# A change to a kernel

A Trainium2 kernel in raw Bass. Each change is traced through the code before it is run; then its result is given, and at the end why.

## The inputs

From the reference program:

~~~python
kernel_name = 'mk_gnn_preln_d4_gnn_r16_3c1c4b'
~~~

The reference program's inputs, by name, type and shape:

~~~text
x: float32 [3125, 128]
src: int32 [100000]
dst: int32 [100000]
edge_type_16: int32 [100000]
edge_weight: float32 [100000]
L0_gnn_W1: float32 [128, 128]
L0_gnn_a_src1: float32 [4, 32]
L0_gnn_a_dst1: float32 [4, 32]
L0_gnn_b1: float32 [128]
L0_gnn_W2: float32 [128, 128]
L0_gnn_a_src2: float32 [4, 32]
L0_gnn_a_dst2: float32 [4, 32]
L0_gnn_b2: float32 [128]
L1_gnn_weights: float32 [4, 128, 128]
L2_gnn_Wself1: float32 [128, 128]
L2_gnn_Wneigh1: float32 [128, 128]
L2_gnn_b1: float32 [128]
L2_gnn_Wself2: float32 [128, 128]
L2_gnn_Wneigh2: float32 [128, 128]
L2_gnn_b2: float32 [128]
L2_gnn_Wself3: float32 [128, 128]
L2_gnn_Wneigh3: float32 [128, 128]
L2_gnn_b3: float32 [128]
L2_gnn_Wskip1: float32 [128, 128]
L2_gnn_Wskip2: float32 [128, 128]
L2_gnn_g1: float32 [128]
L2_gnn_beta1: float32 [128]
L2_gnn_g2: float32 [128]
L2_gnn_beta2: float32 [128]
L2_gnn_g3: float32 [128]
L2_gnn_beta3: float32 [128]
L2_gnn_a1: float32 []
L2_gnn_a2: float32 []
L2_gnn_a3: float32 []
L3_gnn_edge_emb_W: float32 [16, 32]
L3_gnn_msg_W: float32 [128, 160]
L3_gnn_msg_b: float32 [128]
L3_gnn_upd_W: float32 [128, 128]
L3_gnn_upd_b: float32 [128]
L3_gnn_ln_g: float32 [128]
L3_gnn_ln_b: float32 [128]
~~~

## The kernel

This version passes the check below. Parts that the changes do not touch are left out, as marked.

~~~python
from contextlib import ExitStack
import concourse.bass as bass
from concourse import mybir
F32 = mybir.dt.float32
BF16 = mybir.dt.bfloat16
I32 = mybir.dt.int32
ALU = mybir.AluOpType
ACT = mybir.ActivationFunctionType
AX = mybir.AxisListType
N = 3125
D = 128
E = 100000
HEADS = 4
HC = D // HEADS
TYPES = 16
TP = 128
NT = 25
CH = 7
CW = 448
NP = CH * CW
TL = NP - (NT - 1) * TP
XL = N - (NT - 1) * TP
TS = N // NT
EC = 784
# ... lines 25 to 31 stand in the diff
class Order:
    def __init__(self, eng, sem):
        self.eng, self.sem, self.n, self.off = eng, sem, 0, 0
# ... lines 35 to 38 left out
    def add(self, ins):
# ... lines 40 to 43 left out
def sweep(eng, n, body):
    def at(t):
# ... lines 46 to 53 left out
def steps(eng, g, body, order=None, ordered=0, slots=2):
    turns = EC // g // slots
    for i in range(slots):
        body(i, i, i < 2)
    start = order.n if order else 0
    with eng.Fori(1, turns) as i:
        for u in range(slots):
            if order:
                order.off = (i - 1) * (slots * ordered)
            body(i * slots + u, u, False)
    if order:
        assert order.n == start + slots * ordered
        order.n, order.off = start + slots * ordered * (turns - 1), 0
def group(i, g):
    return slice(g * i, g * i + g) if isinstance(i, int) else bass.ds(i * g, g)
class EdgeSteps:
    def __init__(self, g, areas, dt, upto, ones, loaded, rows, eq_done, summed, targets, copied, added):
        self.g, self.upto, self.ones = g, upto, ones
        self.loaded, self.rows, self.eq_done, self.summed = loaded, rows, eq_done, summed
        self.targets, self.copied, self.added = targets, copied, added
        n, d = g * g * TP, g * TP
        size = n + 2 * d
        self.words = size if dt == F32 else (size + 1) // 2
        self.eq, self.diagonal, self.eqd = [], [], []
        for a in areas:
            a = a[:, 0:self.words] if dt == F32 else a[:, 0:self.words].bitcast(dt)
            self.eq.append(a[:, 0:n].rearrange("p (b n) -> p b n", b=g))
            self.diagonal.append(a[:, 0:n + d].rearrange("p (b n) -> p b n", b=g)[:, :, 0:TP])
            self.eqd.append(a[:, n + d:n + 2 * d].rearrange("p (b n) -> p b n", b=g))
def graph_layers(nc, x, src, dst, etype, eweight, W1, as1, ad1, b1, W2, as2, ad2, b2, LW,
# ... lines 84 to 86 left out
    with ExitStack() as ctx:
        def sb(name, shape, dt=F32):
            return ctx.enter_context(nc.sbuf_tensor(name, shape, dt))
        sems = {}
        def S(name):
            if name not in sems:
                sems[name] = ctx.enter_context(nc.semaphore(name))
            return sems[name]
        count_d = nc.dram_tensor("edge_count", [NP * NP + JUNK, 1], F32).ap()
# ... lines 96 to 103 stand in the diff
        X, Dinv, H, Sf, Df, P0, P1, P2, P3 = (arr(k) for k in range(9))
        seg = fm[0:TP, 5 * NP:9 * NP].rearrange("p (h n) -> p h n", h=HEADS)
        tiles = sb("tiles", [128, 3 * NP])
        A = [tiles[0:TP, s * NP:(s + 1) * NP] for s in range(3)]
        NM = sb("node_major", [TP, NT, D])
        hs = sb("stationary_tile", [TP, 3, D])
        edges = sb("edges", [TP, 3, EC], I32)
        srcI, dstI, typeI = (edges[:, k, :] for k in range(3))
# ... lines 112 to 121 left out
        def col(name):
            if name not in col_at:
                col_at[name] = len(col_at)
                assert len(col_at) <= 64
            return cols[:, col_at[name]:col_at[name] + 1]
        s8 = sb("s8", [TP, NT * HEADS])
        s2 = sb("s2", [TP, NT * HEADS])
        s1 = sb("s1", [TP, NT * HEADS])
# ... lines 130 to 137 stand in the diff
              for s in range(3)]
        smaxD = tiles[0:TP, 0:NT * D]
        accs = tiles[:, 8256:8256 + 2 * CW].rearrange("p (g n) -> p g n", g=2)
# ... lines 141 to 147 stand in the diff
        upto_b = sb("upto_b", [TP, TP], BF16)
        ones_b = sb("ones_b", [TP, 2], BF16)
# ... lines 150 to 159 stand in the diff
        jk = sb("junk_step", [TP, 2, GB])
# ... lines 161 to 176 stand in the diff
        SIN = [H, Df, Sf]
        NM_ATT, NM_V, NM_S, NM_MSG, NM_LAST = [1, 2], [3, 4, 5], [6, 7, 8], 9, 10
        SEG_ALL = [HEADS * NT * (k + 1) + 3 * HEADS for k in range(2)]
        BIG = ctx.enter_context(nc.psum_tensor("BIG", [128, CH, 512], F32))
# ... lines 181 to 186 stand in the diff
        ROWS = [(k, h) for k in range(2) for h in range(HEADS)]
        ROWS_AT = {0: ROWS[0:2], 22: ROWS[2:5], 23: ROWS[5:8]}
        def ch(a):
# ... lines 190 to 204 left out
        for n, _ in loads:
            mat(n)
        asel, adel, selA, selB, denA, denB = (mat(n) for n in ("asel", "adel", "selA", "selB", "denA", "denB"))
        pick = sb("pick", [128, HEADS, TP])
        weT = sb("weT", [32, D])
        type_part = sb("type_part", [TYPES, D])
# ... lines 211 to 214 left out
        def _(sp):
            full = (NT - 1) * TP
            sp.dma_start(NM[:, 0:NT - 1, :], x[0:full, :].rearrange("(t p) n -> p t n", p=TP)).then_inc(S("x_loaded"), 16)
            sp.dma_start(NM[0:XL, NT - 1, :], x[full:, :]).then_inc(S("x_loaded"), 16)
            sp.wait_ge(S("zero_tile"), 1)
            for m, flat, sem in ((count_m, count_d, "count_cleared"), (weight_m, weight_d, "weight_cleared")):
                with sp.Fori(0, NT - 1) as t:
# ... lines 222 to 230 stand in the diff
                        sp.wait_ge(S("seg_step"), t * HEADS + (HEADS * NT * k + HEADS))
                    else:
                        sp.wait_ge(S("tile_free"), t + (NT * (k - 2) + 1))
                    n = rows_of(t)
                    sp.dma_start(A[s][0:n, :], matrix[bass.ds(t * TP, TP), :] if not isinstance(t, int)
                                 else matrix[t * TP:t * TP + n, :]).then_inc(S(f"tile_in{s}"), 16)
                sweep(sp, k, body)
            def attention(layer):
                for q in range(CH):
                    base = 25 * (CH * layer + q)
                    def body(t, s, turn):
                        sp.wait_ge(S("w_made"), t + (base + 1))
                        n = rows_of(t)
                        rows_t = bass.ds(t * TP, TP) if not isinstance(t, int) else slice(t * TP, t * TP + n)
# ... lines 245 to 251 stand in the diff
                if layer:
                    sp.wait_ge(S("attended"), 1 * CH)
                stream(count_m, k)
                k += 1
                sp.wait_ge(S("seg_step"), SEG_ALL[layer])
                attention(layer)
            sp.wait_ge(S("attended"), 2 * CH)
            sp.wait_ge(S("weights_added"), 16 * EC)
            for j in range(3):
                stream(weight_m, k)
                k += 1
# ... lines 263 to 275 stand in the diff
        @block.gpsimd
        def _(pool):
            o = Order(pool, S("pool_order"))
            o(nc.gpsimd.memset(A[0], 0.0))
            pool.nop().then_inc(S("zero_tile"), 1)
# ... lines 281 to 285 left out
            pool.nop().then_inc(S("pads_made"), 1)
# ... lines 287 to 297 left out
            o(nc.gpsimd.affine_select(out=ident, in_=ident, compare_op=ALU.not_equal, fill=1.0,
                                      base=0, pattern=[[-1, 128]], channel_multiplier=1))
            o(nc.gpsimd.affine_select(out=upto[:, :], in_=upto[:, :], compare_op=ALU.is_ge, fill=0.0, base=0,
                                      pattern=[[1, TP]], channel_multiplier=-1))
# ... lines 302 to 307 left out
            for g, (sel, den) in enumerate(((selA, denA), (selB, denB))):
                for e in range(2):
                    f = slice(64 * g + HC * e, 64 * g + HC * e + HC)
# ... lines 311 to 317 stand in the diff
                pool.wait_ge(S("edge_targets"), i + 1)
                pool.wait_ge(S("edge_sums"), i + 1)
                if not (first and s == 0):
                    pool.wait_ge(S("counts_added"), i * (16 * GB))
                pool.nop(nofuse=True)
                for a in range(GB):
                    nc.gpsimd.indirect_dma_start(
                        out=count_d, out_offset=bass.IndirectOffsetOnAxis(ap=idx[:, s, a:a + 1], axis=0),
                        in_=vs[:, s, a, 3:4], in_offset=None, bounds_check=NP * NP + JUNK - 1,
                        compute_op=ALU.add).then_inc(S("counts_added"), 16)
            steps(pool, GB, scatter)
            pool.wait_ge(S("counts_added"), 16 * EC)
            pool.nop().then_inc(S("count_done"), 1)
            pool.wait_ge(S("weight_cleared"), 16 * (NT + 1))
            def scatter_weights(i, s, first):
                o(nc.gpsimd.tensor_copy(wvs[:, s, :], wsum[:, group(i, GB)]))
                o(nc.gpsimd.tensor_copy(wis[:, s, :], widx[:, group(i, GB)]))
                if not (first and s == 0):
                    pool.wait_ge(S("weights_added"), i * (16 * GB))
                pool.nop(nofuse=True)
                for a in range(GB):
                    nc.gpsimd.indirect_dma_start(
                        out=weight_d, out_offset=bass.IndirectOffsetOnAxis(ap=wis[:, s, a:a + 1], axis=0),
# ... lines 341 to 378 stand in the diff
            pe.nop().then_inc(S("hp_free"), 3)
            def mm(out_ap, lhsT, rhs, start=True, stop=True):
                return nc.tensor.matmul(out_ap, lhsT, rhs, start=start, stop=stop)
            def product(terms, ready, done, by_chunk=None):
                for sem, v in ready:
                    pe.wait_ge(S(sem), v)
                for b in range(CH):
                    if by_chunk:
                        pe.wait_ge(S(by_chunk[0]), by_chunk[1] + b + 1)
                    for j, (w, a) in enumerate(terms):
                        last = mm(big[:, b, :], w, chunk(a, b), j == 0, j == len(terms) - 1)
                    last.then_inc(S(done), 1)
# ... lines 391 to 393 left out
            def to_node_major(a, ready, strided=False):
                for sem, v in ready:
                    pe.wait_ge(S(sem), v)
                for t in range(NT):
                    n = TS if strided else rows_of(t)
                    nodes = slice(t, N, NT) if strided else slice(t * TP, t * TP + n)
                    last = nc.tensor.transpose(bigT[0:n, t, :], a[:, nodes], ident)
                last.then_inc(S("turned"), 1)
            def to_feature_major(ready):
                for sem, v in ready:
                    pe.wait_ge(S(sem), v)
                for t in range(NT):
                    n = TP if t < NT - 1 else XL
                    last = nc.tensor.transpose(BIG[:, t // 4, (t % 4) * TP:(t % 4) * TP + n], NM[0:n, t, :], ident[0:n, 0:n])
                last.then_inc(S("fm_turned"), 1)
            def key_rows(i, s, e):
                pe.wait_ge(S(e.loaded), i + 1)
                for a in range(e.g):
                    last = nc.tensor.transpose(turned_keys[s][:, a, :],
                                               ks[:, s, a:a + 1].to_broadcast([TP, TP]), ident[0:TP, 0:TP])
                last.then_inc(S(e.rows), 1)
            def count_equal(i, s, first, e):
                pe.wait_ge(S(e.eq_done), i * (e.g + 1) + (e.g + 1))
                if not first:
                    pe.wait_ge(S(e.copied), i - 1)
                    pe.wait_ge(S(e.targets), i - 1)
                for a in range(e.g):
                    mm(counted[s][:, a:a + 1], e.eqd[s][:, a, :], e.ones)
            def sum_values(s, e, value, width):
                for a in range(e.g):
                    for b in range(a + 1):
                        last = mm(BIG[0:TP, 4 + s, a * width:(a + 1) * width], e.eq[s][:, b, a * TP:(a + 1) * TP],
                                  value(b), b == 0, b == a)
                last.then_inc(S(e.summed), 1)
            def edge_results_read(e):
                n = EC // e.g
                pe.wait_ge(S(e.targets), n)
                pe.wait_ge(S(e.copied), n)
                pe.wait_ge(S(e.eq_done), (e.g + 1) * (n + 1))
            def aggregate(j):
                k = 2 + j
                def body(t, s, turn):
                    pe.wait_ge(S(f"tile_in{s}"), (turn + 1) * 16)
                    pe.wait_ge(S("hs_ready"), t + (25 * j + 1))
                    first, stop = isinstance(t, int) and t == 0, isinstance(t, int) and t == NT - 1
                    n = rows_of(t)
                    for b in range(CH):
                        last = mm(big[:, b, :], hs[0:n, s, :], A[s][0:n, b * CW:(b + 1) * CW], first, stop)
# ... lines 442 to 445 left out
            for layer in range(2):
# ... lines 447 to 458 left out
                if layer == 0:
# ... lines 460 to 467 left out
                    def degree(t, s, turn):
                        pe.wait_ge(S(f"tile_in{s}"), (turn + 1) * 16)
                        first, stop = isinstance(t, int) and t == 0, isinstance(t, int) and t == NT - 1
                        n = rows_of(t)
                        for b in range(CH):
                            last = mm(big[:, b, :], ones_m[0:n, :], A[s][0:n, b * CW:(b + 1) * CW], first, stop)
# ... lines 474 to 478 left out
                for t in range(NT):
# ... lines 480 to 482 left out
                    for h in range(HEADS):
                        last = nc.tensor.transpose(BIG[0:n, t % CH, h * TP:(h + 1) * TP],
# ... lines 485 to 487 left out
                for t in range(NT):
                    n = rows_of(t)
                    last = nc.tensor.transpose(BIG[:, t // 4, (t % 4) * TP:(t % 4) * TP + n],
# ... lines 491 to 498 left out
                def place(q):
# ... lines 500 to 509 left out
                for q in range(CH):
                    base = 25 * (CH * layer + q)
                    def body(t, s, turn):
                        if isinstance(t, int) and q + 1 < CH:
                            make_rows(q + 1, ROWS_AT.get(t, []))
                        pe.wait_ge(S("hp_made"), t * 2 + (2 * base + 2))
                        pe.wait_ge(S("w_made"), t + (base + 4))
                        first, stop = isinstance(t, int) and t == 0, isinstance(t, int) and t == NT - 1
                        n = rows_of(t)
                        for h in range(HEADS):
                            g, e = h // 2, h % 2
                            last = mm(att_sum[q % 2][g], hp[s][0:n, g, e * 128:(e + 1) * 128], U[s][0:n, h, :],
                                      first and e == 0, stop and e == 1)
                        last.then_inc(S("hp_free"), 1)
# ... lines 524 to 529 left out
            nc.tensor.transpose(SM[:, 0:128], mat("msgx"), ident)
            nc.tensor.transpose(SM[:, 128:256], mat("updW"), ident)
            nc.tensor.transpose(SM[0:32, 256:384], msge[:, :], ident)
# ... lines 533 to 538 stand in the diff
            product([(mat(f"LW{k}"), V[k]) for k in range(4)], [("v_ready", 4)], "lanczos_out")
            layer_norm(2)
            pe.wait_ge(S("w_copied"), 1)
            mm(SM[0:TYPES, 0:D], embT[:, :], weT[:, :], True, False)
            mm(SM[0:TYPES, 0:D], ones_m[0:1, 0:TYPES], msgb_row[:, :], False, True).then_inc(S("types_made"), 1)
            for j in range(3):
# ... lines 545 to 549 left out
                product([(mat(f"Wself{j + 1}"), SIN[j]), (mat(f"Wneigh{j + 1}"), P0)], [], "sage_out",
                        ("sage_agg", CH * j))
                layer_norm(3 + j)
# ... lines 553 to 575 stand in the diff
        @block.scalar
        def _(act):
            o = Order(act, S("act_order"))
            A_ = nc.scalar.activation
            turned = [0]
            def copy_nm(others=0, strided=False):
# ... lines 582 to 588 left out
                act.nop().then_inc(S("nm_ready"), 1)
            def layer_norm(k):
                for b in range(CH):
                    act.wait_ge(S("ln_cen"), CH * k + b + 1)
                    A_(chunk(LN[k][3], b), chunk(LN[k][1], b), ACT.Square).then_inc(S("ln_square"), 1)
# ... lines 594 to 629 left out
            for layer in range(2):
# ... lines 631 to 636 left out
                if layer == 0:
                    act.wait_ge(S("keys_made"), 1)
                    def load_key(i, s):
                        A_(ks[:, s, :], keyF[:, group(i, GB)], ACT.Copy).then_inc(S("edge_keys"), 1)
# ... lines 641 to 688 left out
                for q in range(CH):
                    base = 25 * (CH * layer + q)
                    def body(t, s, turn):
# ... lines 692 to 697 left out
                        for h in range(HEADS):
# ... lines 699 to 701 left out
                            A_(U[s][0:n, h, :], U[s][0:n, h, :], ACT.Exp, bias=sc).then_inc(S("exp_made"), 1)
# ... lines 703 to 710 left out
                for q in range(CH):
                    A_(chunk(P3, q), chunk(P3, q), ACT.Exp, scale=-1.0).then_inc(S("att_inverse"), 1)
# ... lines 713 to 718 left out
            A_(col("t1"), col("t0"), ACT.Sqrt).then_inc(S("norm2_root"), 1)
            for j in range(3):
                copy_nm()
                copy_slots(j)
                if j == 0:
                    act.wait_ge(S("w_turned"), 1)
                    o(A_(asel, SM[:, 0:128], ACT.Copy))
                    o(A_(adel, SM[:, 128:256], ACT.Copy))
                    o(A_(weT[:, :], SM[0:32, 256:384], ACT.Copy))
                    o(A_(embT[:, :], SM[0:32, 384:384 + TYPES], ACT.Copy))
                    act.nop().then_inc(S("w_copied"), 1)
                act.wait_ge(S("norm2"), j + 2)
                A_(col("t1"), col("t0"), ACT.Sqrt).then_inc(S("norm2_root"), 1)
            layer_norm(2)
            for j in range(3):
                copy_nm()
                copy_slots(3 + j)
                if j == 0:
                    act.wait_ge(S("types_made"), 1)
                    A_(type_part[:, :], SM[0:TYPES, 0:D], ACT.Copy).then_inc(S("types_copied"), 1)
                for b in range(CH):
                    act.wait_ge(S("sage_out"), CH * j + b + 1)
                    A_(chunk(P1, b), big[:, b, :], ACT.Identity, bias=col(f"sb{j + 1}")).then_inc(S("ln_in"), 1)
# ... lines 742 to 773 stand in the diff
        def _(dve):
            v = nc.vector
            o = Order(dve, S("dve_order"))
            dve.nop().then_inc(S("seg_step"), 3 * HEADS)
            dve.nop().then_inc(S("w_made"), 3)
            def signal(name):
                dve.nop().then_inc(S(name), 1)
# ... lines 781 to 786 left out
            def layer_norm(k, relu_to=None):
                src_arr, cen, dev, _ = LN[k]
                for b in range(CH):
                    dve.wait_ge(S("ln_mean"), CH * k + b + 1)
                    v.tensor_tensor(chunk(cen, b), chunk(src_arr, b), big[:, b, :], ALU.subtract).then_inc(S("ln_cen"), 1)
                for b in range(CH):
                    dve.wait_ge(S("ln_scale"), CH * k + b + 1)
                    if relu_to is not None:
                        ins = v.scalar_tensor_tensor(chunk(relu_to, b), chunk(cen, b), 0.0, chunk(dev, b), ALU.max, ALU.mult)
                    else:
                        ins = v.tensor_tensor(chunk(cen, b), chunk(cen, b), chunk(dev, b), ALU.mult)
# ... lines 798 to 811 left out
            def edge_steps(e):
                def equal(i, s, reused):
                    dve.wait_ge(S(e.rows), i + 1)
                    if reused:
                        dve.wait_ge(S(e.summed), i - 1)
                    for b in range(e.g):
                        v.tensor_scalar(e.eq[s][:, b, b * TP:].rearrange("p (a n) -> p a n", n=TP),
                                        turned_keys[s][:, b:e.g, :], ks[:, s, b:b + 1], None,
                                        ALU.is_equal, ALU.add, accum_out=same[:, s, b:b + 1]).then_inc(S(e.eq_done), 1)
                    dve.wait_ge(S(e.eq_done), i * (e.g + 1) + e.g)
                    v.tensor_tensor(e.eqd[s], e.diagonal[s], e.upto[:, :].unsqueeze(1).to_broadcast([TP, e.g, TP]),
                                    ALU.mult).then_inc(S(e.eq_done), 1)
                def body(i, s, first):
                    equal(i + 1, 1 - s, not (first and s == 0))
                    dve.wait_ge(S(e.summed), i + 1)
                    at = group(i, e.g)
                    o(v.tensor_tensor(jk[:, s, 0:e.g], same[:, s, 0:e.g], counted[s][:, 0:e.g], ALU.subtract))
                    if e is build_s:
                        o(v.scalar_tensor_tensor(junkW[:, at], jk[:, s, 0:e.g], 1.0, junkW[:, at], ALU.min, ALU.mult))
                        o(v.tensor_tensor(widx[:, at], junkW[:, at], keyW[:, at], ALU.add))
                        dve.wait_ge(S(e.copied), i + 1)
                        o(v.tensor_reduce(wsum[:, at], vs[:, s, :, 0:3], AX.X, ALU.add))
                    o(v.scalar_tensor_tensor(jk[:, s, 0:e.g], jk[:, s, 0:e.g], 1.0, junkD[:, at], ALU.min, ALU.mult))
                    if not first:
                        dve.wait_ge(S(e.added), i * (16 * e.g) - 16 * e.g)
# ... lines 837 to 846 stand in the diff
                signal("gat_sel")
                dve.wait_ge(S("turned"), 2 * layer + 1)
                for n, t in ((TP, slice(0, NT - 1)), (TL, slice(NT - 1, NT))):
# ... lines 850 to 854 left out
                if layer == 0:
                    o(v.tensor_copy(junk_f[:, :], junk_i[:, :]))
                    dve.wait_ge(S("weights_loaded"), 16 * len(EDGE_ROWS))
                    for a in (keyF, wF):
# ... lines 859 to 868 stand in the diff
                            o(v.tensor_tensor(wF, wF, w3[:, :, k], ALU.subtract))
                    signal("keys_made")
                    edge_steps(build_s)
                    dve.wait_ge(S("edge_keys"), EC // GB + 2)
                    dve.wait_ge(S("edge_values"), EC // GB + 2)
                    dve.wait_ge(S("count_done"), 1)
                def body(t, s, turn):
                    dve.wait_ge(S("mask_made"), t + (NT * layer + 1))
                    n = rows_of(t)
                    for h in range(HEADS):
                        if isinstance(t, int) and t == 0:
                            v.tensor_scalar(seg[:, h, :], A[s], s1[:, h:h + 1], None, ALU.subtract).then_inc(S("seg_step"), 1)
# ... lines 881 to 884 left out
                        v.scalar_tensor_tensor(seg[0:n, h, :], A[s][0:n, :], sc, seg[0:n, h, :], ALU.subtract, ALU.min).then_inc(S("seg_step"), 1)
# ... lines 886 to 929 left out
                for q in range(CH):
                    n = CH * layer + q
                    base = NT * n
                    def body(t, s, turn):
# ... lines 934 to 941 left out
                        v.scalar_tensor_tensor(U[s][0:nr], U[s][0:nr], 1.0, B[s][0:nr, :].unsqueeze(1).to_broadcast([nr, HEADS, CW]),
                                               ALU.min, ALU.mult).then_inc(S("w_made"), 1)
# ... lines 944 to 950 left out
                for q in range(CH):
                    dve.wait_ge(S("att_inverse"), CH * layer + q + 1)
                    v.tensor_tensor(chunk(P1, q), chunk(P2, q), chunk(P3, q), ALU.mult).then_inc(S("att_scaled"), 1)
# ... lines 954 to 958 left out
            square_sum(H, H, "t0")
            o(v.tensor_scalar(col("t0"), col("t0"), 1e-12, None, ALU.max))
            signal("norm2")
            dve.wait_ge(S("norm2_root"), 1)
# ... lines 963 to 968 stand in the diff
                o(v.tensor_scalar(col("alpha"), col("alpha"), -1.0, None, ALU.mult))
                o(v.scalar_tensor_tensor(ch(P1), ch(V[j]), col("alpha"), big, ALU.mult, ALU.add))
                signal("agg_read")
# ... lines 972 to 980 left out
            for b in range(CH):
                dve.wait_ge(S("lanczos_out"), b + 1)
                v.scalar_tensor_tensor(chunk(X, b), big[:, b, :], 0.0, chunk(X, b), ALU.max, ALU.add).then_inc(S("ln_in"), 1)
            layer_norm(2, H)
            dve.wait_ge(S("degree_inverse"), 1)
            for j in range(3):
# ... lines 987 to 995 left out
                for b in range(CH):
                    v.tensor_tensor(chunk(P0, b), big[:, b, :], chunk(Dinv, b), ALU.mult).then_inc(S("sage_agg"), 1)
                layer_norm(3 + j)
                o(v.tensor_scalar(P2, P2, col(f"g{j + 1}"), col(f"beta{j + 1}"), ALU.mult, ALU.add))
                o(v.tensor_scalar(P3, P2, 0.0, col(f"a{j + 1}"), ALU.min, ALU.mult))
                o(v.scalar_tensor_tensor((Sf, Df, P2)[j], P2, 0.0, P3, ALU.max, ALU.add))
# ... lines 1002 to 1023 stand in the diff
            for b in range(CH):
                dve.wait_ge(S("upd_out"), b + 1)
                v.scalar_tensor_tensor(chunk(P1, b), big[:, b, :], col("updb"), chunk(H, b), ALU.add, ALU.add).then_inc(S("ln_in"), 1)
# ... lines 1027 to 1054 left out
~~~

## The check

Each version is built for the chip and then run in the instruction-level simulator with its race detector on. The run must end, and the outputs must be finite and agree with the reference within bounds. A version can fail by a data race, a semaphore race, a deadlock, NaN or inf, wrong values, a read of memory that it has not written, or a refusal by the build. The simulator fills memory that was never written with NaN and refuses most reads of bytes that still belong to an earlier tile.

## Change 1, to the kernel above

~~~diff
--- before.py
+++ after.py
@@ -25,7 +25,11 @@
 EL = E - (TP - 1) * EC
 GB, GM = 8, 2
 JUNK = GB * TP
+NCH = 808
+TURNS = NCH // (4 * GM)
+TW, TN = 112, 28
 ABSENT = 1e30
+assert TW * TN == NP and NCH % (4 * GM) == 0 and NCH >= EC + NT - 1
 assert TS * NT == N and 0 < XL <= TL <= TP and 0 < EL <= EC and EC % (2 * GB) == 0 and EC % (4 * GM) == 0 and NT == 1 + 3 * 7 + 3
 def rows_of(t):
     return TL if isinstance(t, int) and t == NT - 1 else TP
@@ -96,8 +100,8 @@
         weight_d = nc.dram_tensor("edge_weight_sum", [NP * NP + JUNK, 1], F32).ap()
         count_m = count_d[0:NP * NP, :].rearrange("(n d) o -> n (d o)", d=NP)
         weight_m = weight_d[0:NP * NP, :].rearrange("(n d) o -> n (d o)", d=NP)
-        table_d = nc.dram_tensor("message_table", [TYPES * N, D], F32).ap()
-        agg_d = nc.dram_tensor("message_sum", [NP + JUNK, D], F32).ap()
+        table_d = nc.dram_tensor("message_table", [TYPES * NP, D], F32).ap()
+        rec_d = nc.dram_tensor("sorted_edges", [TP * NCH, 2], I32).ap()
         fm = sb("feature_major", [128, 9 * NP])
         def arr(k):
             return fm[:, k * NP:(k + 1) * NP]
@@ -130,8 +134,8 @@
         smax = sb("smax", [TP, NT, HEADS])
         ident, mean_m, ones_m, block_m = mat("ident"), mat("mean"), mat("ones"), mat("block")
         zeros = sb("zeros", [TP, 512])[:, :]
-        junk_i = sb("junk_i", [TP, 2 * GB], I32)
-        junk_f = sb("junk_f", [TP, 2 * GB])
+        junk_i = sb("junk_i", [TP, GB], I32)
+        junk_f = sb("junk_f", [TP, GB])
         U = [tiles[0:TP, s * 1792:(s + 1) * 1792].rearrange("p (h n) -> p h n", h=HEADS) for s in range(3)]
         B = [tiles[0:TP, 5376 + s * CW:5376 + (s + 1) * CW] for s in range(3)]
         hp = [tiles[0:TP, 6720 + s * 512:6720 + (s + 1) * 512].rearrange("p (g n) -> p g n", g=2)
@@ -141,7 +145,6 @@
         rows = fm[0:TP, 3 * NP:3 * NP + 4 * 1792].rearrange("p (s k h n) -> p s k h n", s=2, k=2, h=HEADS)
         e0, ecp = 5 * NP, EC + 2 * GB
         keyF, junkD, wF, keyW, junkW = (fm[0:TP, e0 + k * ecp:e0 + (k + 1) * ecp] for k in range(5))
-        gidx = wF.bitcast(I32)
         e1 = e0 + 5 * ecp
         w3 = fm[0:TP, e1:e1 + 3 * ecp // 2].bitcast(BF16).rearrange("p (c k) -> p c k", k=3)
         upto = sb("upto", [TP, TP])
@@ -150,10 +153,6 @@
         build_s = EdgeSteps(GB, [fm[0:TP, e1 + 3 * ecp // 2:9 * NP], tiles[0:TP, NP:3 * NP]], BF16, upto_b,
                             ones_b[:, 0:1], "edge_keys", "edge_rows", "edge_eq", "edge_summed", "edge_targets",
                             "edge_sums", "counts_added")
-        msg_s = EdgeSteps(GM, [fm[0:TP, e1 + s * 8 * GM * TP:9 * NP] for s in range(2)], F32, upto,
-                          ones_m[0:TP, 0:1], "msg_keys", "msg_rows", "msg_eq", "msg_summed", "msg_targets",
-                          "msg_sums", "messages_added")
-        assert msg_s.words <= 8 * GM * TP
         ks = sb("key_slot", [TP, 2, GB])
         ws = sb("value_slot", [TP, 2, GB, 4], BF16)
         vs = sb("sum_slot", [TP, 2, GB, 4])
@@ -161,16 +160,27 @@
         idx = sb("target", [TP, 2, GB], I32)
         same = sb("same_key", [TP, 2, GB])
         gs = sb("gather_index", [TP, 4, GM], I32)
-        wsum = sb("weight_sums", [TP, EC])
-        widx = sb("weight_targets", [TP, EC], I32)
+        wrec = sb("weights_then_records", [TP, 2 * NCH])
+        wsum, widx = wrec[:, 0:EC], wrec[:, NCH:NCH + EC].bitcast(I32)
+        rec = wrec[:, :].bitcast(I32).rearrange("p (c k) -> p c k", k=2)
         wvs = sb("weight_slot", [TP, 2, GB])
         wis = sb("weight_target_slot", [TP, 2, GB], I32)
-        TR = fm[0:TS, 3 * NP:3 * NP + TYPES * D].rearrange("p (k n) -> p k n", k=TYPES)
-        tab = [a.rearrange("p (t n) -> p t n", t=NT)
-               for a in (tiles[0:TS, 0:NT * D], tiles[0:TS, NT * D:2 * NT * D], fm[0:TS, 9 * NP - NT * D:9 * NP])]
-        assert e1 + 16 * GM * TP <= 9 * NP - NT * D
-        msg = tiles[0:TP, 0:4 * GM * D].rearrange("p (s b n) -> p s b n", s=4, b=GM)
-        summed = tiles[0:TP, 4 * GM * D:6 * GM * D].rearrange("p (s b n) -> p s b n", s=2, b=GM)
+        place_slot = sb("place_slot", [TP, 2, GB], I32)
+        rec_slot = sb("record_slot", [TP, 2, GB, 2], I32)
+        totals, prefix, chunks, starts = (sb(f"bucket_{n}", [TP, NT]) for n in ("totals", "prefix", "chunks", "starts"))
+        chunks_i = sb("bucket_chunks_i", [TP, NT], I32)
+        tile_at = sb("tile_of_chunk", [1, NCH], I32)
+        lane_row = sb("lane_row", [TP, TP])
+        bucket, mark, count, place = (fm[0:TP, 5 * NP + k * EC:5 * NP + (k + 1) * EC] for k in range(4))
+        lane = edges[:, :, :].rearrange("p k c -> p (k c)")[:, 0:NCH].bitcast(F32)
+        TR = fm[0:TW, 3 * NP:3 * NP + TYPES * D].rearrange("p (k n) -> p k n", k=TYPES)
+        tab = [a.rearrange("p (t n) -> p t n", t=TN)
+               for a in (tiles[0:TW, 0:TN * D], tiles[0:TW, TN * D:2 * TN * D], fm[0:TW, 9 * NP - TN * D:9 * NP])]
+        msg_x = fm[0:TW, 5 * NP:5 * NP + TN * D].rearrange("p (t n) -> p t n", t=TN)
+        hot = tiles[0:TP, 2 * TN * D:2 * TN * D + 4 * GM * TP].rearrange("p (s b n) -> p s b n", s=4, b=GM)
+        m0 = 2 * TN * D + 4 * GM * TP
+        msg = tiles[0:TP, m0:m0 + 4 * GM * D].rearrange("p (s b n) -> p s b n", s=4, b=GM)
+        assert m0 + 4 * GM * D <= 3 * NP
         LN = [(X, Sf, Df, Df), (X, P2, P3, P3), (X, P2, P3, P3), (P1, P2, P3, P3), (P1, P2, P3, P3),
               (P1, P2, P3, P3), (X, P2, P3, P3), (P1, P2, P3, P3)]
         V = [H, Sf, Df, P0]
@@ -181,6 +191,7 @@
         SM = ctx.enter_context(nc.psum_tensor("SM", [128, 512], F32))
         big = BIG[:, :, 0:CW]
         bigT = BIG[:, :, :].rearrange("p b (q n) -> p (b q) n", n=128)
+        flat = BIG[:, :, :].rearrange("p b n -> p (b n)")
         turned_keys = [bigT[0:TP, 8 * s:8 * s + 8, 0:TP] for s in range(2)]
         counted = [BIG[0:TP, 6, 0:GB], SM[0:TP, 0:GB]]
         att_sum = [[BIG[:, 0, 0:CW], BIG[:, 1, 0:CW]], [BIG[:, 6, 0:CW], SM[:, 0:CW]]]
@@ -222,9 +233,7 @@
                     sp.dma_start(m[bass.ds(t * TP, TP), :], A[0]).then_inc(S(sem), 16)
                 sp.dma_start(m[full:, :], A[0][0:TL, :]).then_inc(S(sem), 16)
                 sp.dma_start(flat[NP * NP:, :].rearrange("(p o) n -> p (o n)", p=TP), A[0][:, 0:GB]).then_inc(S(sem), 16)
-            for k in range(0, NP + JUNK, TP):
-                n = min(TP, NP + JUNK - k)
-                sp.dma_start(agg_d[k:k + n, :], A[0][0:n, 0:D]).then_inc(S("sums_cleared"), 16)
+            sp.dma_start(rec_d.rearrange("(p c) k -> p (c k)", p=TP), A[0][:, 0:2 * NCH].bitcast(I32)).then_inc(S("records_cleared"), 16)
             def stream(matrix, k):
                 def body(t, s, turn):
                     if k < 2:
@@ -245,7 +254,7 @@
                         sp.dma_start(B[s][0:n, :], count_m[rows_t, q * CW:(q + 1) * CW]).then_inc(S(f"block_in{s}"), 16)
                     sweep(sp, CH * layer + q, body)
             sp.wait_ge(S("weight_cleared"), 16 * (NT + 1))
-            sp.wait_ge(S("sums_cleared"), 16 * ((NP + JUNK + TP - 1) // TP))
+            sp.wait_ge(S("records_cleared"), 16)
             sp.wait_ge(S("count_done"), 1)
             k = 0
             for layer in range(2):
@@ -263,13 +272,12 @@
             for j in range(3):
                 stream(count_m, k)
                 k += 1
+            sp.wait_ge(S("records_sorted"), 16 * EC)
+            sp.dma_start(wrec[:, :].bitcast(I32), rec_d.rearrange("(p c) k -> p (c k)", p=TP)).then_inc(S("records_loaded"), 16)
             for j in range(TYPES):
                 sp.wait_ge(S("table_made"), j + 1)
-                sp.dma_start(table_d[j * N:(j + 1) * N, :].rearrange("(p t) n -> p t n", p=TS),
+                sp.dma_start(table_d[j * NP:(j + 1) * NP, :].rearrange("(p t) n -> p t n", p=TW),
                              tab[j % 3]).then_inc(S(f"table_out{j % 3}"), 16)
-            sp.wait_ge(S("messages_done"), 1)
-            sp.dma_start(NM[:, 0:NT - 1, :], agg_d[0:full, :].rearrange("(t p) n -> p t n", p=TP)).then_inc(S("agg_loaded"), 16)
-            sp.dma_start(NM[0:XL, NT - 1, :], agg_d[full:N, :]).then_inc(S("agg_loaded"), 16)
             sp.wait_ge(S("nm_ready"), NM_LAST)
             sp.dma_start(out.rearrange("(p t) n -> p t n", p=TS), NM[0:TS, :, :]).then_inc(S("out_written"), 16)
             sp.wait_ge(S("out_written"), 16)
@@ -311,7 +319,6 @@
                     o(nc.gpsimd.tensor_copy(sel[64 * e:64 * e + HC, f], ident[64 * e:64 * e + HC, 64 * e:64 * e + HC]))
                     o(nc.gpsimd.memset(den[64 * e + HC:64 * e + HC + 1, f], 1.0))
             o(nc.gpsimd.iota(junk_i[:, 0:GB], pattern=[[TP, GB]], base=NP * NP, channel_multiplier=1))
-            o(nc.gpsimd.iota(junk_i[:, GB:2 * GB], pattern=[[TP, GB]], base=NP, channel_multiplier=1))
             pool.nop().then_inc(S("consts_made"), 1)
             pool.wait_ge(S("count_cleared"), 16 * (NT + 1))
             def scatter(i, s, first):
@@ -341,38 +348,35 @@
                         in_=wvs[:, s, a:a + 1], in_offset=None, bounds_check=NP * NP + JUNK - 1,
                         compute_op=ALU.add).then_inc(S("weights_added"), 16)
             steps(pool, GB, scatter_weights, o, 2)
-            pool.wait_ge(S("sums_cleared"), 16 * ((NP + JUNK + TP - 1) // TP))
+            pool.wait_ge(S("weights_added"), 16 * EC)
+            pool.wait_ge(S("records_cleared"), 16)
+            pool.wait_ge(S("places_made"), 1)
+            def sort_edges(i, s, first):
+                if not first:
+                    pool.wait_ge(S("records_sorted"), i * (16 * GB) - 16 * GB)
+                o(nc.gpsimd.tensor_copy(place_slot[:, s, :], dstI[:, group(i, GB)]))
+                o(nc.gpsimd.tensor_copy(rec_slot[:, s, :, :], edges[:, 0:3:2, group(i, GB)].rearrange("p k c -> p c k")))
+                for a in range(GB):
+                    nc.gpsimd.indirect_dma_start(
+                        out=rec_d, out_offset=bass.IndirectOffsetOnAxis(ap=place_slot[:, s, a:a + 1], axis=0),
+                        in_=rec_slot[:, s, a, :], in_offset=None, bounds_check=TP * NCH - 1).then_inc(S("records_sorted"), 16)
+            steps(pool, GB, sort_edges, o, 2)
             for s in range(3):
                 pool.wait_ge(S(f"table_out{s}"), 16 * ((TYPES + 2 - s) // 3))
-            def gather(i, s):
+            def gather(s):
                 for a in range(GM):
                     nc.gpsimd.indirect_dma_start(
                         out=msg[:, s, a, :], out_offset=None, in_=table_d,
                         in_offset=bass.IndirectOffsetOnAxis(ap=gs[:, s, a:a + 1], axis=0)).then_inc(S(f"gathered{s}"), 16)
-            pool.wait_ge(S("gather_index"), 2)
-            gather(0, 0)
-            gather(1, 1)
-            def messages(i, s, first):
-                pool.wait_ge(S("gather_index"), i + 3)
-                if not first:
-                    pool.wait_ge(S("msg_summed"), i - 1)
-                pool.nop(nofuse=True)
-                gather(i + 2, (s + 2) % 4)
-                pool.wait_ge(S("msg_targets"), i + 1)
-                pool.wait_ge(S("msg_sums"), i + 1)
-                if not (first and s == 0):
-                    pool.wait_ge(S("messages_added"), i * (16 * GM))
-                pool.nop(nofuse=True)
-                for a in range(GM):
-                    nc.gpsimd.indirect_dma_start(
-                        out=agg_d, out_offset=bass.IndirectOffsetOnAxis(ap=idx[:, s % 2, a:a + 1], axis=0),
-                        in_=summed[:, s % 2, a, :], in_offset=None, bounds_check=NP + JUNK - 1,
-                        compute_op=ALU.add).then_inc(S("messages_added"), 16)
-            steps(pool, GM, messages, slots=4)
-            pool.wait_ge(S("messages_added"), 16 * EC)
-            for s in range(2):
-                pool.wait_ge(S(f"gathered{s}"), 16 * GM * (EC // GM // 4 + 1))
-            pool.nop().then_inc(S("messages_done"), 1)
+            for s in range(4):
+                pool.wait_ge(S("gather_index"), s + 1)
+                gather(s)
+            with pool.Fori(1, TURNS) as i:
+                for s in range(4):
+                    pool.wait_ge(S("gather_index"), i * 4 + (s + 1))
+                    pool.wait_ge(S("messages_summed"), i * 4 + (s - 3))
+                    pool.nop(nofuse=True)
+                    gather(s)
         @block.tensor
         def _(pe):
             pe.nop().then_inc(S("tile_free"), 3)
@@ -533,6 +537,10 @@
             nc.tensor.transpose(SM[0:32, 384:384 + TYPES], emb[:, :], ident[0:TYPES, 0:TYPES]).then_inc(S("w_turned"), 1)
             for j in range(3):
                 to_node_major(V[j], [("v_ready", j + 1)])
+                if j == 0:
+                    pe.wait_ge(S("bucket_totals"), 1)
+                    mm(SM[:, 448:448 + NT], upto[:, :], totals[:, :])
+                    mm(SM[:, 480:480 + NT], ones_m, totals[:, :]).then_inc(S("bucket_sums"), 1)
                 pe.wait_ge(S("nm_ready"), NM_V[j])
                 aggregate(j)
                 pe.wait_ge(S("agg_read"), j + 1)
@@ -553,23 +561,28 @@
             layer_norm(6)
             pe.wait_ge(S("h3_ready"), 1)
             pe.wait_ge(S("types_copied"), 1)
-            for t in range(NT):
-                last = mm(bigT[0:TS, t, :], H[:, t:N:NT], asel)
+            for t in range(TN):
+                last = mm(bigT[0:TW, t, :], H[:, t:NP:TN], asel)
             last.then_inc(S("msg_x"), 1)
             pe.wait_ge(S("nm_ready"), NM_MSG)
             for k in range(TYPES):
-                last = mm(bigT[0:TS, k, :], ident[0:TYPES, k:k + 1].to_broadcast([TYPES, TS]), type_part[:, :])
+                last = mm(bigT[0:TW, k, :], ident[0:TYPES, k:k + 1].to_broadcast([TYPES, TW]), type_part[:, :])
             last.then_inc(S("msg_t"), 1)
             pe.wait_ge(S("table_types_copied"), 1)
-            key_rows(0, 0, msg_s)
-            def messages(i, s, first):
-                key_rows(i + 1, 1 - s % 2, msg_s)
-                count_equal(i, s % 2, first, msg_s)
-                pe.wait_ge(S(f"gathered{s}"), i * (4 * GM) + (16 * GM - 4 * GM * s))
-                sum_values(s % 2, msg_s, lambda b: msg[:, s, b, :], D)
-            steps(pe, GM, messages, slots=4)
-            edge_results_read(msg_s)
-            to_feature_major([("agg_loaded", 32)])
+            for b in range(CH):
+                nc.tensor.matmul(BIG[:, b, :], zeros[:, 0:D], zeros, start=True, stop=False, skip_group_check=True)
+            pe.wait_ge(S("tiles_made"), 1)
+            with pe.Fori(0, TURNS) as i:
+                _, at = nc.values_load_multi_w_load_instructions(
+                    tile_at[0:1, group(i, 4 * GM)], engines=[mybir.EngineType.PE], min_val=0, max_val=(NT - 1) * TP,
+                    skip_runtime_bounds_check_because="a count of at most 24 bucket starts, times 128")
+                for s in range(4):
+                    pe.wait_ge(S(f"gathered{s}"), i * (16 * GM) + 16 * GM)
+                    pe.wait_ge(S("lanes_made"), i * 4 + (s + 1))
+                    for a in range(GM):
+                        last = nc.tensor.matmul(flat[:, bass.ds(at[s * GM + a], TP)], msg[:, s, a, :], hot[:, s, a, :],
+                                                start=False, stop=False, skip_group_check=True)
+                    last.then_inc(S("messages_summed"), 1)
             product([(adel, P0)], [("agg_scaled", 1)], "upd_out")
             layer_norm(7)
             to_node_major(X, [("x_final", 1)], strided=True)
@@ -742,32 +755,22 @@
                 layer_norm(3 + j)
             layer_norm(6)
             act.wait_ge(S("msg_x"), 1)
-            o(A_(NM[0:TS, :, :], bigT[0:TS, 0:NT, :], ACT.Copy))
+            o(A_(msg_x, bigT[0:TW, :, :], ACT.Copy))
             act.nop().then_inc(S("nm_ready"), 1)
             act.wait_ge(S("msg_t"), 1)
-            A_(TR, bigT[0:TS, 0:TYPES, :], ACT.Copy).then_inc(S("table_types_copied"), 1)
+            A_(TR, bigT[0:TW, 0:TYPES, :], ACT.Copy).then_inc(S("table_types_copied"), 1)
             for k in range(TYPES):
                 act.wait_ge(S("table_sum"), k + 1)
                 A_(tab[k % 3], tab[k % 3], ACT.Relu).then_inc(S("table_made"), 1)
-            act.wait_ge(S("dst_made"), 1)
+            act.wait_ge(S("records_loaded"), 16)
             def index_slot(i, s):
-                A_(gs[:, s, :], gidx[:, group(i, GM)], ACT.Copy).then_inc(S("gather_index"), 1)
-            for i in range(4):
-                index_slot(i, i)
-            def load_key(i, s):
-                A_(ks[:, s, 0:GM], keyF[:, group(i, GM)], ACT.Copy).then_inc(S("msg_keys"), 1)
-            load_key(0, 0)
-            load_key(1, 1)
-            def messages(i, s, first):
-                act.wait_ge(S("msg_eq"), i * (GM + 1) + GM)
-                load_key(i + 2, s % 2)
-                act.wait_ge(S(f"gathered{s}"), i * (4 * GM) + (16 * GM - 4 * GM * s))
-                index_slot(i + 4, s)
-                act.wait_ge(S("msg_summed"), i + 1)
-                if not first:
-                    act.wait_ge(S("messages_added"), i * (16 * GM) - 16 * GM)
-                A_(summed[:, s % 2, :, :], BIG[0:TP, 4 + s % 2, 0:GM * D].rearrange("p (a n) -> p a n", a=GM), ACT.Copy).then_inc(S("msg_sums"), 1)
-            steps(act, GM, messages, slots=4)
+                A_(gs[:, s, :], rec[:, group(i, GM), 0], ACT.Copy).then_inc(S("gather_index"), 1)
+            for s in range(4):
+                index_slot(s, s)
+            with act.Fori(0, TURNS - 1) as i:
+                for s in range(4):
+                    act.wait_ge(S(f"gathered{s}"), i * (16 * GM) + 16 * GM)
+                    index_slot(i * 4 + (s + 4), s)
             layer_norm(7)
             copy_nm(strided=True)
         @block.vector
@@ -837,10 +840,53 @@
                     v.tensor_tensor(idx[:, s, 0:e.g], jk[:, s, 0:e.g], keyF[:, at], ALU.add).then_inc(S(e.targets), 1)
                 equal(0, 0, False)
                 steps(dve, e.g, body, o, 5 if e is build_s else 2)
-            def junk_steps(g, at, junk=junkD, key=keyF):
+            def junk_steps(g, junk, key):
                 for a in range(g):
                     cut = slice(a, EC, g)
-                    o(v.tensor_scalar(junk[:, cut], key[:, cut], -1.0, junk_f[:, at + a:at + a + 1], ALU.mult, ALU.add))
+                    o(v.tensor_scalar(junk[:, cut], key[:, cut], -1.0, junk_f[:, a:a + 1], ALU.mult, ALU.add))
+            def rank_edges():
+                one = ones_m[:, 0:1].to_broadcast([TP, EC])
+                mark_i = mark.bitcast(I32)
+                o(v.tensor_scalar(mark_i, dstI, 7, None, ALU.logical_shift_right))
+                o(v.tensor_copy(bucket, mark_i))
+                for b in range(NT):
+                    o(v.tensor_scalar(mark, bucket, float(b), None, ALU.is_equal, ALU.add, accum_out=totals[:, b:b + 1]))
+                signal("bucket_totals")
+                dve.wait_ge(S("bucket_sums"), 1)
+                o(v.tensor_tensor(prefix[:, :], SM[:, 448:448 + NT], totals[:, :], ALU.subtract))
+                o(v.tensor_scalar(chunks_i[:, :], SM[:, 480:480 + NT], float(TP - 1), None, ALU.add))
+                o(v.tensor_scalar(chunks_i[:, :], chunks_i[:, :], 7, None, ALU.logical_shift_right))
+                o(v.tensor_copy(chunks[:, :], chunks_i[:, :]))
+                o(v.tensor_tensor_scan(starts[:, :], ones_m[:, 0:1].to_broadcast([TP, NT]), chunks[:, :], 0.0, ALU.mult, ALU.add))
+                o(v.tensor_tensor(starts[:, :], starts[:, :], chunks[:, :], ALU.subtract))
+                o(v.scalar_tensor_tensor(prefix[:, :], starts[:, :], float(TP), prefix[:, :], ALU.mult, ALU.add))
+                o(v.tensor_scalar(prefix[:, :], prefix[:, :], -1.0, None, ALU.add))
+                for b in range(NT):
+                    o(v.tensor_scalar(mark, bucket, float(b), None, ALU.is_equal))
+                    o(v.tensor_tensor_scan(count, one, mark, prefix[:, b:b + 1], ALU.mult, ALU.add))
+                    if b == 0:
+                        o(v.tensor_tensor(place, mark, count, ALU.mult))
+                    else:
+                        o(v.tensor_tensor(mark, mark, count, ALU.mult))
+                        o(v.tensor_tensor(place, place, mark, ALU.add))
+                o(v.scalar_tensor_tensor(srcI, typeI, float(NP), srcI, ALU.mult, ALU.add))
+                o(v.scalar_tensor_tensor(typeI, bucket, -float(TP), dstI, ALU.mult, ALU.add))
+                o(v.tensor_scalar(typeI, typeI, 1.0, None, ALU.add))
+                o(v.tensor_copy(dstI, place))
+                o(v.tensor_scalar(mark_i, dstI, 7, None, ALU.logical_shift_right))
+                o(v.tensor_scalar(dstI, dstI, TP - 1, None, ALU.bitwise_and))
+                o(v.scalar_tensor_tensor(dstI, dstI, float(NCH), mark_i, ALU.mult, ALU.add))
+                signal("places_made")
+                number, tile = P0[0:1, 0:NCH], P0[0:1, NCH:2 * NCH]
+                one = ones_m[0:1, 0:1].to_broadcast([1, NCH])
+                o(v.tensor_tensor_scan(number, one, one, -1.0, ALU.mult, ALU.add))
+                o(v.tensor_scalar(tile, number, starts[0:1, 1:2], None, ALU.is_ge))
+                for b in range(2, NT):
+                    o(v.scalar_tensor_tensor(tile, number, starts[0:1, b:b + 1], tile, ALU.is_ge, ALU.add))
+                o(v.tensor_scalar(tile_at[:, :], tile, float(TP), None, ALU.mult))
+                one = ones_m[:, 0:1].to_broadcast([TP, TP])
+                o(v.tensor_tensor_scan(lane_row[:, :], one, one, 0.0, ALU.mult, ALU.add))
+                signal("tiles_made")
             for layer in range(2):
                 o(v.tensor_scalar(asel, block_m, col("as1" if layer == 0 else "as2"), None, ALU.mult))
                 o(v.tensor_scalar(adel, block_m, col("ad1" if layer == 0 else "ad2"), None, ALU.mult))
@@ -859,10 +905,10 @@
                         o(v.memset(a[:, EC:], 0.0))
                     o(v.tensor_copy(keyF[:, 0:EC], dstI))
                     o(v.scalar_tensor_tensor(keyF[:, 0:EC], srcI, float(NP), keyF[:, 0:EC], ALU.mult, ALU.add))
-                    junk_steps(GB, 0)
+                    junk_steps(GB, junkD, keyF)
                     o(v.tensor_copy(keyW[:, 0:EC], srcI))
                     o(v.scalar_tensor_tensor(keyW[:, 0:EC], dstI, float(NP), keyW[:, 0:EC], ALU.mult, ALU.add))
-                    junk_steps(GB, 0, junkW, keyW)
+                    junk_steps(GB, junkW, keyW)
                     for k in range(3):
                         o(v.tensor_copy(w3[:, :, k], wF))
                         if k < 2:
@@ -963,6 +1009,7 @@
             o(v.reciprocal(col("t2"), col("t1")))
             o(v.tensor_scalar(H, H, col("t2"), None, ALU.mult))
             signal("v_ready")
+            rank_edges()
             for j in range(3):
                 dve.wait_ge(S("tile_free"), NT * (j + 1) + 3)
                 o(v.tensor_tensor_reduce(ch(P2), big, ch(V[j]), 1.0, 0.0, ALU.mult, ALU.add, col("alpha")))
@@ -1002,22 +1049,25 @@
             add_to_x(P2)
             layer_norm(6, H)
             signal("h3_ready")
-            o(v.tensor_copy(keyF[:, 0:EC], dstI))
-            o(v.memset(keyF[:, EC:], 0.0))
-            junk_steps(GM, GB)
-            o(v.memset(gidx[:, EC:], 0))
-            o(v.scalar_tensor_tensor(gidx[:, 0:EC], typeI, float(N), srcI, ALU.mult, ALU.add))
-            signal("dst_made")
             dve.wait_ge(S("nm_ready"), NM_MSG)
             dve.wait_ge(S("table_types_copied"), 1)
             for k in range(TYPES):
                 if k >= 3:
                     dve.wait_ge(S(f"table_out{k % 3}"), 16 * (k // 3))
-                v.tensor_tensor(tab[k % 3], NM[0:TS, :, :], TR[:, k, :].unsqueeze(1).to_broadcast([TS, NT, D]),
+                v.tensor_tensor(tab[k % 3], msg_x, TR[:, k, :].unsqueeze(1).to_broadcast([TW, TN, D]),
                                 ALU.add).then_inc(S("table_sum"), 1)
-            edge_steps(msg_s)
-            dve.wait_ge(S("msg_keys"), EC // GM + 2)
-            dve.wait_ge(S("fm_turned"), 2)
+            dve.wait_ge(S("records_loaded"), 16)
+            o(v.tensor_copy(lane, rec[:, :, 1]))
+            def lanes(i, s):
+                v.tensor_tensor(hot[:, s, :, :], lane_row[:, :].unsqueeze(1).to_broadcast([TP, GM, TP]),
+                                lane[:, group(i, GM)].unsqueeze(2).to_broadcast([TP, GM, TP]), ALU.is_equal).then_inc(S("lanes_made"), 1)
+            for s in range(4):
+                lanes(s, s)
+            with dve.Fori(1, TURNS) as i:
+                for s in range(4):
+                    dve.wait_ge(S("messages_summed"), i * 4 + (s - 3))
+                    lanes(i * 4 + s, s)
+            dve.wait_ge(S("messages_summed"), 4 * TURNS)
             from_turned(ALU.mult, P0, Dinv)
             o(v.memset(P0[:, N:NP], 0.0))
             signal("agg_scaled")
~~~

### Trace

1. Hunks in order.
- Constants: NCH = 808, TURNS = 101, TW = 112, TN = 28.
- DRAM: `table_d` has 16*3136 rows. `rec_d` (128*808 rows of two int32) replaces `agg_d`.
- Layout: `junk_i`/`junk_f` halve; `gidx` and `msg_s` go; `wrec` holds wsum/widx, then records. New: `place_slot`, `rec_slot`, `totals`, `prefix`, `chunks`, `starts`, `tile_at`, `lane_row`, `hot`, `lane`, `msg_x`. `flat` views BIG's 7 banks.
- SP: clears `rec_d`, reloads it after `records_sorted`, stores the larger table.
- Pool: `sort_edges` scatters records; gathers use four slots.
- PE: two products into SM 448:473 and 480:505, 28 table products, zeroing of BIG, a loop with register offsets.
- ACT: `msg_x`, TR, index slots.
- DVE: `rank_edges`, `lanes`; the old edge steps for messages go.

2. Does NCH cover every case? There are 128*784 = 100352 records; 25 rounded-up buckets need at most floor((100352 + 25*127)/128) = 808 chunks. The assertion also needs 784+24 = 808, and 808/8 = 101 turns exactly.

3. Is the place arithmetic right? `upto` keeps column m >= partition p, so its product is an inclusive prefix over partitions; subtracting `totals` makes it exclusive. Adding 128*starts, subtracting 1, then scanning with that as initial value gives zero-based places. Place r becomes row (r & 127)*808 + (r >> 7), at most 103423, exact in fp32 and inside `rec_d`. The reload view `(p c) k -> p (c k)` puts lane on partitions and chunk on columns, which agrees.

4. Do unfilled records add anything? They are zero: table row 0, lane 0. Real lanes are `dst - 128*bucket + 1`, and `lane_row` scans from 0 to give 1..128, so lane 0 matches no column. Row 0 is a real written row. The pad-edge indices are made in unseen lines.

5. Who holds the reused bytes? `bucket`, `mark`, `count`, `place` are 4*784 = 3136 words, exactly P0; `number`/`tile` then take 1616 words of it on the same engine after `dstI` has been built, under `o(...)`. `msg_x` is 3584 words from P0, so it also takes P1's first 448; it is written after `h3_ready`, when X, H and Dinv carry the live values. `tab[2]` is the last 3584 words of `fm`, clear of `msg_x`. In `tiles`, the tables end at 7168, `hot` at 8192, `msg` at 9216, under 9408. `wrec` is overwritten by the reload only after `records_sorted` reaches 16*784, and Pool starts sorting after `weights_added` is full.

6. Does SM collide? PE writes SM after `bucket_totals`; DVE reads it after `bucket_sums`. ACT's copies of SM 0:400 follow `copy_slots(0)`, which must fill 25 turns of three `hs` slots; its waits are in left-out lines. If they pace on PE's aggregate, as three slots require, ACT follows these products in PE order. ACT and DVE both only read afterwards; nothing printed orders those two reads, though DVE reads at once and ACT only after many tile loads. The Trainium skill, on PSUM, counts read against read as a collision too, so a small doubt remains.

7. Table indexing: column `t:NP:TN` puts node 28*p+t at partition p, and the store `(p t) n -> p t n` with p=112 writes row 28*p+t. The gather index `type*3136+src` agrees. `bigT` has 28 slices, all seven banks.

8. Accumulation: each bank gets a zero product with `start=True` over all 512 columns, so its bits are set, and later products with `start=False` add. `flat` offsets are multiples of 128 up to 3072, so a 128-column output stays in one bank. The zeroing comes after `nm_ready` and `table_types_copied`, so ACT's reads are done. DVE reads after 404 = 4*101 increments. The layout, features by nodes, is what `from_turned` used before.

9. Message loop counters. Pool's first four gathers wait for 1..4 indices. At turn 1, slot 0, it waits for index 5 and `messages_summed` 1, so the old user of that slot is done. At turn 50, slot 2: index 203, summed 199. Last, turn 100, slot 3: index 404, summed 400. Each gather adds 32 to its own `gathered{s}`; PE and ACT wait for 32*(i+1). No later gather of that slot can start before ACT refills `gs` and PE has summed, so this count has one meaning. ACT's last refill is index 403, columns 806:808. DVE's `hot` slots use the same i*4+s-3.

10. Now `sort_edges`, 98 steps in two slots, GB = 8, so 128 increments per step on the single `records_sorted`. The wait is `if not first: pool.wait_ge(S("records_sorted"), i * (16 * GB) - 16 * GB)`.
- i=0: no wait; copies to slot 0; 8 scatters, 128 increments to come.
- i=1: `first` is true; no wait; copies to slot 1; 8 more scatters while the first 8 may be in flight.
- i=2: wait for 128, then `place_slot[:, 0]` and `rec_slot[:, 0]` are overwritten.

Does 128 mean that step 0 has landed? Up to 256 increments are possible at that point. Any 128 of them from 16 scatters satisfy it, including some from step 1 while a step-0 engine is still reading its slot.

11. Could something else order steps 0 and 1? The two `o(...)` copies of step 1 concern Pool computation only, and `steps` adds no DMA wait. All are issued from Pool, but the Trainium skill, on DMA, says that nothing orders DMAs across the 16 engines and that two in-flight DMAs sharing one semaphore make a partial count ambiguous, asking for one semaphore per slot. Issue order therefore does not close the question.

12. How do neighbouring loops differ? `scatter` and `scatter_weights` wait for `i * (16 * GB)` before issuing step i: all earlier increments, so one step at a time is in flight. In the DVE edge steps the wait `i * (16 * e.g) - 16 * e.g` is sound because Pool holds step i-1 back until (i-1)*128 is reached. `sort_edges` takes that later-by-one wait without the full wait. A middle trip, i=50, waits for 6272 while steps 48 and 49 may both be in flight, with 6400 possible. The final wait for 16*784 = 12544 is the total and is sound.

13. Weighing: indexing, accumulation and the message ring hold. The partial wait on `records_sorted` can be met by different increments from the third step on, before any message is summed. The same gap also lets Pool overwrite a slot still being read, but the ambiguous wait itself is met first. The forecast is a semaphore race; the remaining doubt is whether the detector takes scatters of one Pool queue as completing in order.

Verdict before the run: it fails with a semaphore race (chance of passing: 22 in 100).

### Result

The version failed with a data race.

~~~text
PsumBankConflict: PSUM bank conflict (core 0): Activation READ(SM) and the earlier DVE READ(SM) both use PSUM bank 7, partitions 0-31, and nothing orders them: the earlier instruction is DVE instruction #3683 and engine Activation is only synchronized with DVE instructions through #3681.
Prior Instruction I-13680 : DVE TensorScalarPtr wait:S[dve_order]>=634 out=[dt.int32@bucket_chunks_i_set:[[25, 128], [1, 25]]] in=[dt.float32@SM_set+480:[[512, 128], [1, 25]], 127] op0=AluOpType.add reverse0=False op1=AluOpType.bypass reverse1=False apply_transpose=False is_tensor_scalar_addr=False is_scalar_tensor_tensor=False is_tensor_tensor_scan=False negate_second_output=False  update:S[dve_order]++1
Current Instruction I-9518 : ACT Activation wait:S[w_turned]>=1 out=[dt.float32@consts_set+2560:[[3328, 128], [1, 128]]] in=[dt.float32@SM_set:[[512, 128], [1, 128]], 0, 1, 0] func=ActivationFunctionType.Copy  update:S[act_order]++1
~~~

## Trying a fix

Step 6 left this as a doubt: DVE #3683 fills `chunks_i` from `SM` at 480, and Activation I-9518, waiting only on `w_turned`, reads bank 7, with DVE known through #3681. ACT needs a signal after that read. Step 10's separate partial wait on `records_sorted` is mended too.

~~~diff
--- before.py
+++ after.py
@@ -353,6 +353,6 @@
             pool.wait_ge(S("places_made"), 1)
             def sort_edges(i, s, first):
-                if not first:
-                    pool.wait_ge(S("records_sorted"), i * (16 * GB) - 16 * GB)
+                if not (first and s == 0):
+                    pool.wait_ge(S("records_sorted"), i * (16 * GB))
                 o(nc.gpsimd.tensor_copy(place_slot[:, s, :], dstI[:, group(i, GB)]))
                 o(nc.gpsimd.tensor_copy(rec_slot[:, s, :, :], edges[:, 0:3:2, group(i, GB)].rearrange("p k c -> p c k")))
@@ -736,4 +736,5 @@
                 if j == 0:
                     act.wait_ge(S("w_turned"), 1)
+                    act.wait_ge(S("bucket_sums_read"), 1)
                     o(A_(asel, SM[:, 0:128], ACT.Copy))
                     o(A_(adel, SM[:, 128:256], ACT.Copy))
@@ -856,4 +857,5 @@
                 o(v.tensor_tensor(prefix[:, :], SM[:, 448:448 + NT], totals[:, :], ALU.subtract))
                 o(v.tensor_scalar(chunks_i[:, :], SM[:, 480:480 + NT], float(TP - 1), None, ALU.add))
+                signal("bucket_sums_read")
                 o(v.tensor_scalar(chunks_i[:, :], chunks_i[:, :], 7, None, ALU.logical_shift_right))
                 o(v.tensor_copy(chunks[:, :], chunks_i[:, :]))
~~~

The signal follows both DVE reads of `SM`, and DVE reaches it without needing ACT's weight copies, so the bank is ordered and no cycle arises. Each sorting step now waits for every increment issued before it, so no uncounted one can fill the count. One semaphore is added. The remaining risks are a hidden fault further on: unordered scatters into `rec_d` within one step, the register offsets on PE, or the reused areas. Chance of passing: 66 in 100.

The patched version passed the check.

The run confirms that the patched version passes the check; it was not run on a chip. The signal after DVE's two `SM` reads, awaited before ACT's copies, cures the reported fault if `Order`, left out, makes the nop wait for them. The `records_sorted` hunk closes step 10's gap but was not tested alone, and it gives up the overlap of two sorting steps; one semaphore per slot would keep it.

## Why change 1 failed

The rule comes from the Trainium skill's PSUM page: ScalarE and VectorE must not access one bank and quadrant at once, even when both only read at disjoint columns. Before the change no DVE access to `SM` stood there, so ACT's copies were safe.

A chip is exposed too: overlapping reads raise `PSUM_COLLISION` and return mostly wrong data. Whether these two would overlap in time is not run.

The trace in hindsight. Step 6 went wrong. It found the pair and the read-against-read rule, and wrote "nothing printed orders those two reads". It then reduced this to "a small doubt" because "DVE reads at once and ACT only after many tile loads". Elapsed time was taken for an order. PE raises `bucket_sums` before DVE's reads, and DVE's next signal in `rank_edges` is `places_made`, which goes to Pool. The waits inside `copy_nm` and `copy_slots` are left out; the message settles that they supply none. Step 13 then left the pair out of its ranking.

Steps 10 to 12 describe a real ambiguity: with 256 increments possible, a wait for 128 on `records_sorted` does not identify step 0. Step 1's increments are ordered neither after that wait nor after the increments it should count, since Pool issues step 1's scatters before that wait and with no wait for step 0. The run reported the bank conflict instead, so how the checker treats that wait is not run. In the patched version step i waits for `i * (16 * GB)`, all that was issued before it, so i=2 waits for all 256.

To carry over. When a change adds an access, read or write, to a PSUM bank and quadrant that another engine also accesses, look for a wait that orders the two: a semaphore raised after one access completes and awaited before the other, directly or through a chain of waits on other engines. Disjoint columns, two reads, or a long expected gap do not replace it.
